# A change to a kernel

A Trainium2 kernel in raw Bass. Each change is traced through the code before it is run; then its result is given, and at the end why.

## The inputs

From the reference program:

~~~python
kernel_name = 'mk_cond_seq_d2_seqx_r4_d69f15'
~~~

The reference program's inputs, by name, type and shape:

~~~text
x: float32 [16, 256, 256]
cond_1024: float32 [16, 256]
condB_cfgscale: float32 [16]
L0_cond_norm_in_w: float32 [256]
L0_cond_pre_w: float32 [256, 256]
L0_cond_harm_w: float32 [256, 16]
L0_cond_harm_b: float32 [256]
L0_cond_style_w: float32 [256, 256]
L0_cond_merge_w: float32 [256, 512]
L0_cond_merge_b: float32 [256]
L0_cond_ffn_w1: float32 [1024, 256]
L0_cond_ffn_b1: float32 [1024]
L0_cond_ffn_w2: float32 [256, 1024]
L0_cond_ffn_b2: float32 [256]
L0_cond_norm_out_w: float32 [256]
L1_cond_W_ada: float32 [256, 256]
L1_cond_b_ada: float32 [256]
L1_cond_ln1_g: float32 [256]
L1_cond_ln1_b: float32 [256]
L1_cond_Wqkv: float32 [3072, 256]
L1_cond_qn_g: float32 [64]
L1_cond_qn_b: float32 [64]
L1_cond_kn_g: float32 [64]
L1_cond_kn_b: float32 [64]
L1_cond_Wout: float32 [256, 1024]
L1_cond_mlp_g: float32 [256]
L1_cond_mlp_b: float32 [256]
L1_cond_Wgate: float32 [8, 256]
L1_cond_fc1s: float32 [8, 1024, 256]
L1_cond_b1s: float32 [8, 1024]
L1_cond_fc2s: float32 [8, 256, 1024]
L1_cond_b2s: float32 [8, 256]
~~~

## The kernel

This version passes the check below. Parts that the changes do not touch are left out, as marked.

~~~python
from contextlib import ExitStack
import numpy as np
import concourse.bass as bass
from concourse import mybir
F32 = mybir.dt.float32
F32R = mybir.dt.float32r
I32 = mybir.dt.int32
U32 = mybir.dt.uint32
ALU = mybir.AluOpType
ACT = mybir.ActivationFunctionType
AX = mybir.AxisListType.X
P = 128
NB, T, D = 16, 256, 256
TT, KT = T // P, D // P
# ... lines 15 to 18 left out
H, HD = 16, 64
HW = H * HD
E, DD = 8, 1024
CAP = TOKENS // E
# ... lines 23 to 26 left out
def live(b):
    return not isinstance(b, int) or 0 <= b < NB
def wait(eng, sem, per, b, n):
    if n <= 0:
        b, n = b - 1, n + per
    if live(b):
        eng.wait_ge(sem, b * per + n)
# ... lines 34 to 46 left out
        self.before = self.base + self.n
# ... lines 48 to 101 left out
def build(nc, a, out):
    top = ExitStack()
    with top:
# ... lines 105 to 108 left out
        banks = [top.enter_context(nc.psum_tensor(f"bank{i}", [P, 512], F32)) for i in range(8)]
# ... lines 110 to 116 left out
        logit = sbuf(top, "logit", [P, TILES, E])
# ... lines 118 to 120 left out
        o_kept = [[nc.dram_tensor(f"kept_o{p}{i}", [P, H // 2 * T], F32).ap() for p in "hl"] for i in range(LATE - 1)]
        out_weights = wo_h, wo_l, o_h, o_l, kept
        landing, center, wgate = sbuf(top, "landing", [P, 4, H // 2 * T]), sbuf(top, "center", [P, P]), sbuf(top, "wgate", [P, KT, E])
# ... lines 124 to 154 left out
def first_block(nc, a, exponent, banks, ident, x1_rows, hbias, cols, target_rows, load_attention, weights, rows_of, out_weights, spent, sbuf, sems):
# ... lines 156 to 160 left out
    with s:
# ... lines 162 to 168 left out
        def part(rows, n):
# ... lines 170 to 172 left out
        raw = part(P, 5632)
        cond_t, silu_t, style_w, ada_w = (part(P, KT * n).rearrange("p (k n) -> p k n", k=KT) for n in (NB, NB, D, D))
        harm, harm_w, harm_b = part(16, T), part(16, D), part(P, D)
        trow, tsq, tss, cfg = part(NB, D + 2), part(NB, D), part(NB, 1), part(NB, 1)
# ... lines 177 to 185 left out
        def high_part(eng, i):
            hi, _, at, n, _, _, arrived = pieces[i]
            eng.wait_ge(arrived, 16)
            nc.scalar.activation(hi[:, :, :].rearrange("p k n -> p (k n)"), raw[:, at:at + n], ACT.Copy).then_inc(hi_done, 1)
# ... lines 190 to 212 left out
        h_h, h_l = (part[:, F1 // P:F1 // P + KT, :] for part in out_weights[2:4])
        hid = sbuf(s, "hid", [P, F1 // P, T])
        hid_h, hid_l = (part[:, 0:F1 // P, :] for part in out_weights[2:4])
# ... lines 216 to 234 left out
        with nc.Block() as block:
# ... lines 236 to 438 left out
            def _(act):
                def gelu(b, g):
# ... lines 441 to 448 left out
                    nc.scalar.activation(hid_h[:, 2 * g:2 * g + 2, :], hid[:, 2 * g:2 * g + 2, :], ACT.Copy).then_inc(hid_hi, 1)
# ... lines 450 to 453 left out
                def weight_high(f):
                    act.wait_ge(centered, f + 1)
                    nc.scalar.activation(wq_h[:, f // 4, f % 4 * 512:(f % 4 + 1) * 512], wq_banks[f][:, :], ACT.Copy).then_inc(wq_hi, 1)
                def step(t):
# ... lines 458 to 477 left out
                    if live(new):
                        wait(act, xn_T, 1, new, 1)
                        wait(act, folded, 1, new - 1, 1)
                        for k in range(KT):
                            last = nc.scalar.activation(xnT[:, k, 0:T], xn_bank[:, k * T:(k + 1) * T], ACT.Copy,
# ... lines 483 to 496 left out
                    if live(far):
                        wait(act, xT_in, 16, far, 16)
                        wait(act, mrg_done, 1, nxt, 1)
                        nc.scalar.activation(xT_h[:, :, :], xT[:, :, :], ACT.Copy).then_inc(xT_hi, 1)
# ... lines 501 to 506 left out
                    if live(far):
                        wait(act, bl_T, 1, far, 1)
                        wait(act, mrg_done, 1, nxt, 1)
                        nc.scalar.activation(bl_h[:, :, :].rearrange("p k t -> p (k t)"), bl_bank[:, :], ACT.Copy).then_inc(bl_hi, 1)
                    if live(now):
                        gelu(now, 1)
                    if live(nxt):
                        wait(act, h_T, 1, nxt, 1)
                        wait(act, h_split, 1, now, 1)
                        for k in range(KT):
                            last = nc.scalar.activation(hT[:, k, :], hn_bank[:, k * T:(k + 1) * T], ACT.Copy,
# ... lines 518 to 531 left out
                    if at(t, NB - 3):
                        act.wait_ge(att_loaded, 80)
                        for k in range(KT):
                            nc.scalar.activation(wq_h[:, k, 2 * HW:], v_raw[:, k, :], ACT.Copy).then_inc(wv_hi, 1)
# ... lines 536 to 754 left out
PAIRS = H // 2
# ... lines 756 to 766 left out
QKC = 4
def pair_at(t, s, lag, odd):
    return (t, s - lag, odd) if s >= lag else (t - 1, s - lag + PAIRS, 1 - odd)
# ... lines 770 to 775 left out
def taken_at(t, s, odd):
    if t == NB:
        return [(t - 1, q, 1 - odd, 1) for q in {0: (PAIRS - 3, PAIRS - 2), 2: (PAIRS - 1,)}.get(s, ())]
    before = (t, s - 1) if s > 0 else (t - 1, PAIRS - 1)
    made = values_at(*before, 0)
    return [(b, q, odd if b == t else 1 - odd, len(made)) for b, q, _ in made[0:1]]
def chunks_at(t, s):
    if s < 0:
        t, s = t - 1, s + PAIRS
# ... lines 785 to 789 left out
def fill_at(t, i):
    if i < 0:
        t, i = t - 1, i + 2 * PAIRS
# ... lines 793 to 800 left out
def attention(nc, exponent, weights, rows_of, banks, ident, x1_rows, hbias, cols, x2_rows, logit, out, a, halves, out_weights, o_kept, o_stored,
# ... lines 802 to 805 left out
    FIRST_HI, FIRST_LO = 4, 1
    wq_h, wq_l, x1, aT, a_h, a_l, stats, moment, var_eps, rstd, norm_sems = rows_of
    x1_in, spread_in, spread_out, normed_x, tr_h, out_h, a_hi, a_lo, x1_out = norm_sems
    s = ExitStack()
    with s:
        x2, x2n = sbuf(s, "x2", [P, TT, D]), sbuf(s, "x2n", [P, TT, D])
        ew_h, ew_l = (sbuf(s, f"ew_{p}", [P, 512], F32R) for p in "hl")
        wc, from_o, parts_of = sbuf(s, "wc", [P, PAIRS, 2 * E], F32R), sbuf(s, "from_o", [2 * E, T]), sbuf(s, "parts_of", [2 * E, E])
        flat = lambda t: t.rearrange("p k n -> p (k n)")
        out_stats, out_moment = sbuf(s, "out_stats", [P, TT, 6]), sbuf(s, "out_moment", [P, TT, 2])
        out_var, out_rstd = sbuf(s, "out_var", [P, TT]), sbuf(s, "out_rstd", [P, TT])
        raw = landing[:, 0:2, :].rearrange("p i (m n) -> p (i m) n", n=512)
        raw_sq = [sbuf(s, f"raw_sq{i}", [P, 512]) for i in range(2)]
        ssq = sbuf(s, "ssq", [P, TT, 2 * H])
        rq, rt = sbuf(s, "rq", [P, TT, 2 * H]), sbuf(s, "rt", [P, 2 * H])
        logs = sbuf(s, "logs", [P, 2 * H])
        qT_h, qT_l, kT_h, kT_l = (sbuf(s, n, [P, 12, T], F32R) for n in ("qT_h", "qT_l", "kT_h", "kT_l"))
        v = [landing[:, 2 + i, :].rearrange("p (t n) -> p t n", t=TT) for i in range(2)]
        shift = sbuf(s, "shift", [P, 4, TT])
        prob = [sbuf(s, f"prob{i}", [P, TT, T]) for i in range(4)]
        pT = [sbuf(s, f"pT{i}", [P, TT, T]) for i in range(4)]
        denom, share = sbuf(s, "denom", [P, 4, TT]), sbuf(s, "share_p", [P, 4, TT])
        proj = sbuf(s, "proj", [P, TT, D])
        x2T = proj
        ew_raw = ew_l[:, :].bitcast(F32)
        tr, chunk_bank, score_bank, pT_bank, o_bank = banks[0], banks[1:3], banks[3:5], banks[5:7], banks[7]
        (x1_again_in, tr_proj, tr_x2, tr_gates, tr_qk, out_proj, out_x2, out_gates, out_qk,
         qk_hi, qk_lo, chunk_done, chunk_out, summed, rooted, seeded, normed, scored, lowest, exped, inverted, shared, pT_done, pT_act, pT_dve,
         pv_done, o_hi, o_lo, x2_done, ew_piece, out_spread, out_root, out_normed, links) = sems(
            s, "x1_again_in tr_proj tr_x2 tr_gates tr_qk out_proj out_x2 out_gates out_qk "
               "qk_hi qk_lo chunk_done chunk_out summed rooted seeded normed scored lowest exped inverted shared pT_done pT_act pT_dve "
# ... lines 837 to 842 stand in the diff
            return isinstance(b, int) and b == NB - 1
        def o_at(q, its):
            return q + 2 * its if q < 2 else q + 2
        def alone(b, q):
# ... lines 847 to 853 stand in the diff
        def o_part(o, q, its, n):
            return o[:, o_at(q, its):o_at(q, its) + n, :].rearrange("p k t -> p (k t)")
        def block_of(parts, j, its):
            e = QK_ORDER[j]
            part = parts[e % QKC // 2]
            at = 4 + 4 * its if e % 2 else 0
            return part[:, at:at + 4, e // QKC * P:(e // QKC + 1) * P]
        def raw_block(j):
            return raw[:, QK_ORDER[j], :].rearrange("p (m n) -> p m n", m=4)
        drained = {"h": out_h, "x2": out_x2, "gates": out_gates, "qk": out_qk}
        def tr_free(eng, t, name, j):
            at = [f[:2] for f in TR_FILLS].index((name, j))
            while True:
                at -= 1
                if at < 0:
                    at, t = at + len(TR_FILLS), t - 1
                    if isinstance(t, int) and t < -3:
                        return
                n, j, _ = TR_FILLS[at]
                b = t + TR_LAG[n]
                if live(b):
                    eng.wait_ge(drained[n], b * TR_PER[n] + j + 1)
                    return
        def steps(step):
            for t in range(-2, NB + 2):
                step(t, t % 2)
        with nc.Block() as block:
            @block.sync
            def _(sp):
                def piece(tensor, b, odd):
                    return tensor[bass.ds((b - odd) * (P // 8), P // 4), :].rearrange("r (c n) -> (r c) n", n=512)
                def load_piece(b, odd):
                    sp.dma_start(ew_raw[:, :], piece(a[("fc1s", "fc2s")[odd]], b, odd)).then_inc(ew_piece, 16)
                def store_piece(b, odd):
                    wait(sp, ew_piece, 32, b, 32)
                    for n, part in enumerate((ew_h, ew_l)):
                        sp.dma_start(piece(halves[odd * 2 + n], b, odd), part[:, :].bitcast(F32)).then_inc(ew_stored, 16)
                def keep_o(b, qs):
                    for q in qs:
                        wait(sp, o_lo, PAIRS, b, q + 2)
                        for n, part in enumerate((o_h, o_l)):
                            sp.dma_start(o_kept[b - LATE_FROM][n][:, q * T:(q + 2) * T],
                                         o_part(part, q, b % 2, 2).bitcast(F32)).then_inc(o_stored, 16)
                def step(t, odd):
                    if t == -1:
                        for q in range(4):
                            sp.dma_start(prob[q][:, :, :], a["woutT"][:, q * T:(q + 1) * T].rearrange("(k p) n -> p k n", p=P)).then_inc(wc_in, 16)
# ... lines 901 to 917 left out
                            wait(sp, x1_again_in, 16, b - 1, 16)
                            sp.wait_ge(x2n_stored, 16 * LATE_FROM)
                        sp.dma_start(x1_of(b)[:, :, :], x1_rows[bass.ds(b * T, T), :].rearrange("(t p) d -> p t d", p=P)).then_inc(x1_again_in, 16)
                    b = t + 3
                    if live(b) and b > 1:
                        wait(sp, tr_h, 1, b - 1, 1)
                        sp.dma_start(x1[:, :, :], x1_rows[bass.ds(b * T, T), :].rearrange("(t p) d -> p t d", p=P)).then_inc(x1_in, 16)
                    if live(t):
                        store_piece(t, odd)
                    if live(t) and live(t + 1):
                        sp.wait_ge(ew_stored, 32 * (t + 1))
                        load_piece(t + 1, 1 - odd)
                    b = t - 1
                    if live(b) and not is_late(b):
                        wait(sp, x2_done, 1, b, 1)
                        sp.dma_start(out[bass.ds(b * T, T), :].rearrange("(t p) d -> p t d", p=P), x2[:, :, :]).then_inc(x2_stored, 16)
                steps(step)
            @block.tensor
            def _(pe):
                def logit_weights():
                    pe.wait_ge(wc_in, WC_IN + 64)
                    for m in range(PAIRS):
                        for k in range(KT):
                            last = nc.tensor.matmul(score_bank[0][:, m * E:(m + 1) * E], prob[m // 2][:, k, m % 2 * P:(m % 2 + 1) * P], wgate[:, k, :],
                                                    start=(k == 0), stop=(k == KT - 1))
                    last.then_inc(wc_made, 1)
                def scores(t, s, odd):
                    if first(t) and s == 0:
                        pe.wait_ge(wc_done, NB + 2)
                    if s == 0:
# ... lines 948 to 960 stand in the diff
                def transposes(b, q):
                    wait(pe, pT_act, PAIRS, b, q)
                    wait(pe, pT_dve, PAIRS, b, q)
                    for side in range(2):
                        wait(pe, shared, H, b, 2 * q + side + 1)
                        for m in range(TT):
                            for n in range(TT):
                                last = nc.tensor.transpose(pT_bank[side][:, m * T + n * P:m * T + (n + 1) * P],
                                                           prob[q % 2 * 2 + side][:, n, m * P:(m + 1) * P], ident[:, :])
                        last.then_inc(pT_done, 1)
# ... lines 971 to 979 stand in the diff
                        for side in range(2):
                            h = 2 * q + side
                            last = nc.tensor.matmul(values_bank(b, q)[side * HD:(side + 1) * HD, :], v[its][:, m, h * HD:(h + 1) * HD],
                                                    pT[q % 2 * 2 + side][:, m, :], start=(m == 0), stop=(m == TT - 1))
                    last.then_inc(pv_done, 1)
                def project(b, n, its):
                    wait(pe, o_lo, PAIRS, b, PAIRS)
                    wait(pe, chunk_out, 12, b + 2, 7 + n)
                    if first(b):
                        pe.wait_ge(wo_lo, FIRST_LO + 4)
                    product(nc, chunk_bank[n][:, 0:D], lambda k: (o_h[:, o_at(k, its), n * P:(n + 1) * P], o_l[:, o_at(k, its), n * P:(n + 1) * P]),
                            lambda k: (wo_h[:, k, :], wo_l[:, k, :]), range(HW // P)).then_inc(tr_proj, 1)
                def logits_of(b, half, its):
                    wait(pe, o_lo, PAIRS, b, 4 * half + 4)
# ... lines 994 to 1005 stand in the diff
                def chunk(b, j):
                    n, c = CHUNKS[j]
                    if j == 0:
                        wait(pe, a_hi, 1, b, 1)
                        wait(pe, a_lo, 1, b, 1)
                    wait(pe, chunk_out, 12, b, j - 1)
                    if j in (8, 9):
                        wait(pe, out_proj, TT, b - 2, j - 7)
                    product(nc, chunk_bank[j % 2][:, :],
                            lambda k: (a_h[:, k, n * P:(n + 1) * P], a_l[:, k, n * P:(n + 1) * P]),
                            lambda k: (wq_h[:, k, c * 512:(c + 1) * 512], wq_l[:, k, c * 512:(c + 1) * 512]),
                            range(KT)).then_inc(chunk_done, 1)
                def fill(t, i):
                    b, name, j = fill_at(t, i)
                    if name is None or not live(b) or name == "h" and first(b):
                        return
                    if name == "h":
                        wait(pe, normed_x, TT, b, TT)
                    if name == "qk":
                        wait(pe, normed, 8, b, j + 1)
                    if name == "x2" and is_late(b):
                        wait(pe, x1_again_in, 16, b, 16)
                    elif name == "x2":
                        wait(pe, x2_done, 1, b, 1)
                    if name == "gates":
                        wait(pe, out_x2, 1, b, 1)
                        if is_late(b):
# ... lines 1033 to 1038 stand in the diff
                        for k in range(KT):
                            for n in range(TT):
                                last = nc.tensor.transpose(tr[:, k * T + n * P:k * T + (n + 1) * P], x1[:, n, k * P:(k + 1) * P], ident[:, :])
                        last.then_inc(tr_h, 1)
                    if name == "qk":
                        for m in range(4):
                            last = nc.tensor.transpose(tr[:, m * P:(m + 1) * P], raw_block(j)[:, m, :], ident[:, :])
                        last.then_inc(tr_qk, 1)
                    if name == "x2":
                        for k in range(KT):
                            for n in range(TT):
                                last = nc.tensor.transpose(tr[:, k * T + n * P:k * T + (n + 1) * P], x1_of(b)[:, n, k * P:(k + 1) * P], ident[:, :])
                        last.then_inc(tr_x2, 1)
                    if name == "gates":
                        for n in range(TT):
                            for k in range(KT):
                                last = nc.tensor.matmul(tr[:, n * E:(n + 1) * E], x2T[:, k, n * P:(n + 1) * P], wgate[:, k, :],
                                                        start=(k == 0), stop=(k == KT - 1 and not is_late(b)))
                            if is_late(b):
                                last = nc.tensor.matmul(tr[:, n * E:(n + 1) * E], from_o[:, n * P:(n + 1) * P], parts_of[:, :], start=False, stop=True)
                        last.then_inc(tr_gates, 1)
                def finish(t, its):
                    values(t - 1, PAIRS - 2, its)
                    transposes(t - 1, PAIRS - 1)
                    logits_of(t - 1, 0, its)
                    values(t - 1, PAIRS - 1, its)
                    logits_of(t - 1, 1, its)
                    fill(t, 3)
                def step(t, odd):
                    if isinstance(t, int) and t == NB:
                        finish(t, 1 - odd)
                        return
                    for s in range(PAIRS):
                        b, q, _ = pair_at(t, s, 1, odd)
                        if live(t):
                            scores(t, s, odd)
                        if live(b):
                            transposes(b, q)
                        fill(t, 2 * s)
                        for c, j in chunks_at(t, s):
                            if live(c):
                                chunk(c, j)
                        if t == -1 and s == 2:
                            logit_weights()
                        if not closing(t):
                            if s in PROJ_PAIRS and live(t - 1) and not is_late(t - 1):
                                project(t - 1, PROJ_PAIRS.index(s), 1 - odd)
                            if s == LATE_PAIR[False] and live(t - 1) and is_late(t - 1):
                                logits_of(t - 1, 0, 1 - odd)
                                logits_of(t - 1, 1, 1 - odd)
                            fill(t, 2 * s + 1)
                        for b, q, its in values_at(t, s, odd):
                            if live(b):
                                values(b, q, its)
                        if closing(t):
                            if s == LATE_PAIR[True]:
                                logits_of(t - 1, 0, 1 - odd)
                                logits_of(t - 1, 1, 1 - odd)
                            fill(t, 2 * s + 1)
                steps(step)
            @block.scalar
            def _(act):
                def exps(t, s, sides):
                    for side in sides:
                        at = s % 2 * 2 + side
# ... lines 1104 to 1110 stand in the diff
                    wait(act, rooted, 2 * TT, b, 2 * n + 1)
                    nc.scalar.activation(logs[:, :], ssq[:, n, :], ACT.Ln).then_inc(seeded, 1)
                    wait(act, seeded, 2 * TT, b, 2 * n + 1)
                    wait(act, normed, 8, b - 1, (n + 1) * QKC)
                    nc.scalar.activation(rq[:, n, :], logs[:, :], ACT.Exp, scale=-0.5).then_inc(seeded, 1)
                def empty(b, name, j, its):
                    if name is None or not live(b) or name == "h" and first(b):
                        return
                    if name == "h":
                        wait(act, tr_h, 1, b, 1)
                        wait(act, a_lo, 1, b - 1, 1)
                        for k in range(KT):
                            last = nc.scalar.activation(aT[:, k, :], tr[:, k * T:(k + 1) * T], ACT.Identity,
                                                        bias=hbias[:, k, bass.ds(b, 1)], scale=cols[:, LN1_G + k:LN1_G + k + 1])
                        last.then_inc(out_h, 1)
                    if name == "qk":
                        wait(act, tr_qk, 8, b, j + 1)
                        g = QN_G if QK_ORDER[j] % QKC < 2 else KN_G
                        nc.scalar.activation(raw_block(j), tr[:, :].rearrange("p (m n) -> p m n", m=4), ACT.Identity,
                                             bias=cols[:, g + 1:g + 2], scale=cols[:, g:g + 1]).then_inc(out_qk, 1)
                    if name == "x2":
                        wait(act, tr_x2, 1, b, 1)
                        if is_late(b):
                            wait(act, tr_gates, 1, b - 1, 1)
                        nc.scalar.activation(x2T[:, :, :].rearrange("p k n -> p (k n)"), tr[:, :], ACT.Copy).then_inc(out_x2, 1)
                    if name == "gates":
                        wait(act, tr_gates, 1, b, 1)
                        nc.scalar.activation(logit[:, bass.ds(b * TT, TT), :], tr[:, 0:TT * E].rearrange("p (n e) -> p n e", n=TT), ACT.Copy).then_inc(out_gates, 1)
                def projected(b, n):
                    wait(act, tr_proj, TT, b, n + 1)
                    wait(act, tr_gates, 1, b - 1, 1)
                    nc.scalar.activation(proj[:, n, :], chunk_bank[n][:, 0:D], ACT.Copy).then_inc(out_proj, 1)
# ... lines 1143 to 1149 stand in the diff
                    if c < QKC:
                        e = n * QKC + c
                        wait(act, qk_lo, 8, b - 1, QK_ORDER.index(e) + 1)
                        nc.scalar.activation(raw[:, e, :], chunk_bank[j % 2][:, :], ACT.Copy)
                        wait(act, summed, 8, b, e - 1)
                        nc.scalar.activation(raw_sq[e % 2][:, :], chunk_bank[j % 2][:, :], ACT.Square).then_inc(chunk_out, 1)
                    else:
                        wait(act, pv_done, PAIRS, b - 2, PAIRS)
                        if isinstance(b, int) and b == 1:
                            act.wait_ge(wo_lo, FIRST_LO + 4)
                        nc.scalar.activation(v[1 - odd][:, n, (c - QKC) * 512:(c - QKC + 1) * 512], chunk_bank[j % 2][:, :], ACT.Copy).then_inc(chunk_out, 1)
                def high_parts(t, s, js, odd):
                    for j in js:
                        if live(t + 1) and HIGH_PAIR[j] == s:
                            if t == -1 and j == 0:
                                act.wait_ge(x1_out, 16 * NB)
                            wait(act, out_qk, 8, t + 1, j + 1)
                            nc.scalar.activation(block_of((qT_h, kT_h), j, 1 - odd), raw_block(j), ACT.Copy).then_inc(qk_hi, 1)
                def step(t, odd):
                    for s in range(PAIRS):
                        if not closing(t) and not closing(t - 1):
                            if s - 1 in PROJ_PAIRS and live(t - 1) and not is_late(t - 1):
                                projected(t - 1, PROJ_PAIRS.index(s - 1))
                            if s - 1 == LATE_PAIR[False] and live(t - 1) and is_late(t - 1):
                                logits_out(t - 1)
                            empty(*fill_at(t, 2 * s - 1), 1 - odd)
                        for b, q, its, n in taken_at(t, s, odd):
                            if live(b):
                                wait(act, pv_done, PAIRS, b, q + n)
                                if q in (0, 2):
# ... lines 1180 to 1183 left out
                                nc.scalar.activation(o_part(o_h, q, its, n), result_of(b, q, n), ACT.Copy).then_inc(o_hi, n)
                        if closing(t) and s - 1 == LATE_PAIR[True] or closing(t - 1) and s == 2:
                            logits_out(t - 1)
                        if closing(t) or closing(t - 1):
# ... lines 1188 to 1191 left out
                        late = t == LAST_NEAR[0] and s == PAIRS - 1
# ... lines 1193 to 1199 left out
                        if live(b):
                            wait(act, pT_done, H, b, 2 * q + 1)
                            wait(act, pv_done, PAIRS, b, q - 1)
                            nc.scalar.activation(pT[q % 2 * 2][:, :, :].rearrange("p m n -> p (m n)"), pT_bank[0][:, :], ACT.Copy).then_inc(pT_act, 1)
# ... lines 1204 to 1210 left out
                        for q in range(4):
                            if t == -1 and s == WOUT_HIGH_PAIR[q]:
                                nc.scalar.activation(flat(wo_h[:, :, :])[:, q * 512:(q + 1) * 512], flat(o_raw)[:, q * 512:(q + 1) * 512], ACT.Copy).then_inc(wo_hi, 1)
                        if live(t) and s == PIECE_PAIRS[0]:
                            wait(act, ew_piece, 32, t, 16)
                            wait(act, ew_stored, 32, t - 1, 32)
                            nc.scalar.activation(ew_h[:, :], ew_raw[:, :], ACT.Copy).then_inc(ew_piece, 8)
                steps(step)
            @block.gpsimd
            def _(pool):
                def norm(b, i):
                    for n in range(TT):
                        c = i - NORM_SLOT[n]
                        if live(b) and 0 <= c < QKC:
# ... lines 1225 to 1227 left out
                            part, c = raw[:, e, :].rearrange("p (h d) -> p h d", h=8), e % QKC
                            nc.gpsimd.tensor_tensor(part, part, rq[:, n, c * 8:(c + 1) * 8].unsqueeze(2).to_broadcast([P, 8, HD]), ALU.mult).then_inc(normed, 1)
# ... lines 1230 to 1235 left out
                def divide(t, s, side):
                    at = s % 2 * 2 + side
                    wait(pool, inverted, H, t, 2 * s + side + 1)
                    nc.gpsimd.tensor_tensor(prob[at][:, :, :], prob[at][:, :, :], share[:, at, :].unsqueeze(2).to_broadcast([P, TT, T]),
                                            ALU.mult).then_inc(shared, 1)
                def step(t, odd):
                    far, new, old = t + 2, t + 1, t - 1
                    for s in range(PAIRS):
# ... lines 1244 to 1252 left out
                        if live(old) and not is_late(old) and s == X2_PAIR:
                            wait(pool, out_proj, TT, old, TT)
# ... lines 1255 to 1269 left out
            def _(dve):
# ... lines 1271 to 1293 left out
                    if live(next_) and 0 <= k < TT:
                        link.note(nc.vector.bn_aggr(moment[:, k, :], stats[:, k, :]))
                    if live(next_) and k == TT:
                        link.settle()
                        nc.vector.tensor_scalar(var_eps[:, :], moment[:, :, 1], LN_EPS, None, ALU.add).then_inc(spread_in, 1)
                    k = spot if i == APPLY_SLOT else -1
                    if live(next_) and 0 <= k < TT:
                        wait(dve, spread_out, 1, next_, 1)
                        nc.vector.tensor_scalar(x1[:, k, :], x1[:, k, :], moment[:, k, 0:1], rstd[:, k:k + 1], ALU.subtract, ALU.mult).then_inc(normed_x, 1)
                def out_norm(t, s, part):
                    if s == OUT_STATS_PAIR and live(t - 1) and not is_late(t - 1):
                        if part < TT:
                            wait(dve, x2_done, 1, t - 1, 1)
                            link.note(nc.vector.bn_stats(out_stats[:, part, :], x2[:, part, :]))
                        elif part == TT:
                            link.settle()
                        elif part <= 2 * TT:
                            n = part - TT - 1
                            link.note(nc.vector.bn_aggr(out_moment[:, n, :], out_stats[:, n, :]))
                        else:
                            link.settle()
                            nc.vector.tensor_scalar(out_var[:, :], out_moment[:, :, 1], LN_EPS, None, ALU.add).then_inc(out_spread, 1)
                    if s == OUT_APPLY_PAIR and live(t - 2) and not is_late(t - 2) and part < TT:
                        wait(dve, out_root, 1, t - 2, 1)
                        wait(dve, x2n_stored, 16, t - 3, 16)
                        nc.vector.tensor_scalar(x2n[:, part, :], x2[:, part, :], out_moment[:, part, 0:1], out_rstd[:, part:part + 1],
                                                ALU.subtract, ALU.mult).then_inc(out_normed, 1)
                def total(b, j):
                    n, c = CHUNKS[j]
                    if live(b) and c < QKC:
                        wait(dve, chunk_out, 12, b, j + 1)
# ... lines 1325 to 1331 stand in the diff
                    wait(dve, shared, H, t, 2 * s + side - 3)
                    nc.vector.reciprocal(share[:, at, :], denom[:, at, :]).then_inc(inverted, 1)
                def logit_weights():
                    made = score_bank[0][:, 0:PAIRS * E].rearrange("p (k e) -> p k e", e=E)
                    dve.wait_ge(wc_made, NB + 1)
                    link(nc.vector.tensor_copy(wc[:, :, 0:E], made))
                    nc.vector.tensor_tensor(wc[:, :, E:2 * E], made, wc[:, :, 0:E].bitcast(F32), ALU.subtract).then_inc(wc_done, 1)
                    nc.vector.tensor_tensor(parts_of[:, :], ident[0:2 * E, 0:E], ident[0:2 * E, E:2 * E], ALU.add).then_inc(wc_done, 1)
                def step(t, odd):
                    far = t + 2
# ... lines 1342 to 1348 stand in the diff
                            if live(b):
                                wait(dve, o_hi, PAIRS, b, q + n)
                                nc.vector.tensor_tensor(o_part(o_l, q, its, n), result_of(b, q, n), o_part(o_h, q, its, n).bitcast(F32), ALU.subtract).then_inc(o_lo, n)
                        if live(t):
                            invert(t, s, 0)
                        b, q, _ = pair_at(t, s, 1, odd)
                        if live(b):
# ... lines 1356 to 1361 stand in the diff
                            out_norm(t, s, part)
                        if before:
                            total(*before[0])
                        chains(t, i, 2)
                        if live(t + 3) and i == LN_SLOT:
# ... lines 1367 to 1372 stand in the diff
                        for spot in range(3, SPOTS):
                            chains(t, i, spot)
                        if before:
                            total(*before[1])
                        chains(t, i + 1, 0)
                        if live(far) and not first(far) and s == SPLIT_PAIR:
                            wait(dve, out_h, 1, far, 1)
                            wait(dve, chunk_done, 12, far - 1, 12)
                            nc.vector.tensor_copy(a_h[:, :, :], aT[:, :, :]).then_inc(a_hi, 1)
                        for spot in range(1, SPOTS):
                            chains(t, i + 1, spot)
                        if t == -1 and s == 2:
                            logit_weights()
                        for j in range(8):
                            if t == -1 and LOW_PLACE[j][0] == s:
                                dve.wait_ge(qk_hi, j + 1)
                                nc.vector.tensor_tensor(block_of((qT_l, kT_l), j, 1 - odd), raw_block(j),
                                                        block_of((qT_h, kT_h), j, 1 - odd).bitcast(F32), ALU.subtract).then_inc(qk_lo, 1)
                        if t == -1 and s >= PAIRS - 4:
                            q = s - PAIRS + 4
                            dve.wait_ge(wo_hi, FIRST_HI + q + 1)
                            nc.vector.tensor_tensor(flat(wo_l[:, :, :])[:, q * 512:(q + 1) * 512], flat(o_raw)[:, q * 512:(q + 1) * 512],
                                                    flat(wo_h[:, :, :])[:, q * 512:(q + 1) * 512].bitcast(F32), ALU.subtract).then_inc(wo_lo, 1)
                        if live(t) and s == PIECE_PAIRS[1]:
                            wait(dve, ew_piece, 32, t, 24)
                            wait(dve, ew_stored, 32, t - 1, 32)
                            nc.vector.tensor_tensor(ew_l[:, :], ew_raw[:, :], ew_h[:, :].bitcast(F32), ALU.subtract).then_inc(ew_piece, 8)
                steps(step)
LATE_STEPS = [2] * 12 + [0] * 3
TAKEN_IN, SPREAD_IN, NORMED_IN = {4: 1, 8: 2, 12: 3}, {5: 1, 9: 2, 13: 3}, {1: 0, 7: 1, 11: 2}
def experts(nc, a, exponent, landing, halves, banks, ident, cols, x1_rows, x2_rows, logit, out, stored, out_weights, o_kept, o_stored,
# ... lines 1404 to 1407 left out
    with s:
# ... lines 1409 to 1411 left out
        gates = sbuf(s, "gates", [P, TILES, E])
        gate_h, gate_l = (sbuf(s, f"gate_{p}", [P, TILES, E], F32R) for p in "hl")
        low, high = (sbuf(s, f"slot_{n}", [P, TILES, E], I32) for n in ("low", "high"))
        b1 = sbuf(s, "b1", [P, E * G2])
        w1_h, w1_l = ([sbuf(s, f"ew1_{p}{i}", [P, KT, DD], F32R) for i in range(2)] for p in "hl")
        w2_h, w2_l = ([sbuf(s, f"ew2_{p}{i}", [P, G2, D], F32R) for i in range(2)] for p in "hl")
        b2 = sbuf(s, "eb2", [P, E, D])
# ... lines 1419 to 1424 left out
        def idle_products(n, bank=7, at=0):
# ... lines 1426 to 1434 left out
        with ExitStack() as u:
# ... lines 1436 to 1447 left out
            side = sbuf(u, "side", [P, 5])
# ... lines 1449 to 1452 left out
            above_b, tied_b = (sbuf(u, n, [P, TILES, E], mybir.dt.bfloat16) for n in ("above_b", "tied_b"))
            mask_count = sbuf(u, "mask_count", [P, 4], F32R)
            ahead = sbuf(u, "ahead", [P, 3, P], F32R)
            tied_in, above_at, tied_at = (sbuf(u, n, [P, TILES, E]) for n in ("tied_in", "above_at", "tied_at"))
            slot_i = sbuf(u, "slot_i", [P, TILES, E], I32)
            flat = lambda t: t[:, :, :].rearrange("p t e -> p (t e)")
            (loaded, centred, exped, gated, tr_gates, counted, totalled, found, spread_found, masked, masks_out, ranked,
# ... lines 1460 to 1471 left out
            signed, tried = exped, gated
            round_banks = banks[1], banks[3]
            with nc.Block() as block:
                @block.sync
                def _(sp):
# ... lines 1477 to 1482 left out
                    def load_late_o(i):
                        for part, kept in zip(late_o[i], o_kept[LATE_ORDER[i] - LATE_FROM]):
                            sp.dma_start(part.rearrange("p k n -> p (k n)").bitcast(F32), kept).then_inc(late_in[i], 16)
# ... lines 1486 to 1495 left out
                    sp.dma_start(b2[:, :, :], a["b2s"].unsqueeze(0).to_broadcast([P, E, D])).then_inc(b2_in, 16)
# ... lines 1497 to 1516 left out
                def _(act):
                    def row(tiles, i):
                        return tiles[i // TT][:, i % TT, :]
                    def take(i):
                        act.wait_ge(late_made, NB + i + 1)
                        nc.scalar.activation(row(late_x, i), late_bank(i), ACT.Copy, accum_out=late_sum[:, i:i + 1]).then_inc(late_taken, 1)
                    def spread_of(i):
                        act.wait_ge(late_taken, NB + i + 1)
                        nc.scalar.activation(late_mean[:, i:i + 1], late_sum[:, i:i + 1], ACT.Copy, scale=-1.0 / D).then_inc(late_centred, 1)
# ... lines 1526 to 1533 left out
                    nc.scalar.activation(gates[:, :, :], gates[:, :, :], ACT.Exp).then_inc(exped, 1)
# ... lines 1535 to 1599 left out
                def _(dve):
                    link = Links(dve, links)
                    vec = nc.vector
                    wide = lambda t: t[:, :].unsqueeze(2).to_broadcast([P, TILES, E])
# ... lines 1604 to 1608 left out
                    vec.memset(side[:, 0:4], 1.0)
                    vec.memset(side[:, 4:5], -1.0)
# ... lines 1611 to 1613 left out
                    link(vec.reduce_max(peak[:, :], logit[:, :, :], AX))
                    vec.tensor_tensor(gates[:, :, :], logit[:, :, :], wide(peak), ALU.subtract).then_inc(centred, 1)
                    dve.wait_ge(exped, 1)
                    link(vec.tensor_reduce(denom[:, :], gates[:, :, :], AX, ALU.add))
# ... lines 1618 to 1641 left out
                    for n in range(DIGITS):
# ... lines 1643 to 1661 left out
                        link.note(vec.tensor_reduce(prefix[:, :], passed[:, :], AX, ALU.max))
# ... lines 1663 to 1668 left out
                        if n != HIGH_DIGITS - 1:
                            vec.scalar_tensor_tensor(trial[:, :], side[:, :], prefix[:, 0:1], units[:, :], ALU.mult, ALU.add).then_inc(tried, 1)
# ... lines 1671 to 1677 left out
                    for mask, test in ((tied_b, ALU.is_equal), (above_b, ALU.is_gt)):
                        vec.tensor_tensor(mask[:, :, :], gates[:, :, :], banks[2][:, 0:E].unsqueeze(1).to_broadcast([P, TILES, E]), test).then_inc(masks_out, 1)
# ... lines 1680 to 1711 left out
        def there(e):
            return not isinstance(e, int) or 0 <= e < E
# ... lines 1714 to 1720 left out
        def steps(step):
            for t in range(-3, E):
                step(t, t % 2)
        def final(e):
            return isinstance(e, int) and e == E - 1
# ... lines 1726 to 1731 left out
        with nc.Block() as block:
# ... lines 1733 to 1807 left out
            def _(act):
                def step(t, odd):
                    new = t + 1
                    if there(t):
                        act.wait_ge(b1_in, 16)
                        for m in range(G2):
# ... lines 1814 to 1819 left out
                            nc.scalar.activation(hid_h[:, m, :], hid[:, m, :], ACT.Copy).then_inc(hid_hi, 1)
                    if there(t) and there(new) and not first(t):
                        act.wait_ge(raw_in, t * 32 + (0 if final(new) else 16))
                        for q in range(4):
                            nc.scalar.activation(piece(w2_h[1 - odd], q), w2_raw[1 - odd][:, q * 512:(q + 1) * 512], ACT.Copy).then_inc(w_hi, 1)
# ... lines 1825 to 1831 left out
                    if there(t) and there(later):
                        act.wait_ge(raw_in, t * 32 + 16)
                        for q in range(4):
                            nc.scalar.activation(piece(w1_h[odd], q), w1_raw[odd][:, q * 512:(q + 1) * 512], ACT.Copy).then_inc(w_hi, 1)
                steps(step)
            @block.gpsimd
            def _(pool):
# ... lines 1839 to 1866 left out
                pool.wait_ge(scattered, 16 * CC * E)
            @block.vector
            def _(dve):
# ... lines 1870 to 1886 left out
                def step(t, odd):
# ... lines 1888 to 1910 left out
                    if there(later):
# ... lines 1912 to 1916 left out
                        link(vec.tensor_reduce(fields[:, :, :].rearrange("p f c -> p (f c)"), picked[:, :, :], AX, ALU.add))
# ... lines 1918 to 1943 left out
def tables():
    r = np.arange(P)
    t = [r[:, None] < r[None, :], r[:, None] % E == r[None, :] % E, r[:, None] % 32 == r[None, :] % 32,
         (r[:, None] % E == r[None, :] % E) & (r[:, None] < r[None, :])]
# ... lines 1948 to 1953 left out
def laid_out(v):
# ... lines 1955 to 1967 left out
    return {
# ... lines 1969 to 1977 left out
        "tables": tables(), "counts": counts(), "b1s": c(f("L1_cond_b1s").reshape(E * G2, P).T), "b2s": c(f("L1_cond_b2s")),
        "fc1s": c(f("L1_cond_fc1s").transpose(0, 2, 1).reshape(E, KT, P, DD).transpose(0, 2, 1, 3).reshape(E * P, KT * DD)),
        "fc2s": c(f("L1_cond_fc2s").transpose(0, 2, 1).reshape(E, G2, P, D).transpose(0, 2, 1, 3).reshape(E * P, G2 * D)),
# ... lines 1981 to 1998 left out
~~~

## The check

Each version is built for the chip and then run in the instruction-level simulator with its race detector on. The run must end, and the outputs must be finite and agree with the reference within bounds. A version can fail by a data race, a semaphore race, a deadlock, NaN or inf, wrong values, a read of memory that it has not written, or a refusal by the build. The simulator fills memory that was never written with NaN and refuses most reads of bytes that still belong to an earlier tile. The race detector takes semaphore waits and drains, with what follows from them, as order. Queue order serves between TensorE's matmuls and transposes, except in the row-tile case below; on another engine it does not order a compute instruction's write after an earlier compute instruction's read, whatever the distance. It also counts as data races, when nothing orders them, two engines on one PSUM bank and 32-partition quadrant, reads included; two matmuls from different row tiles of one tiling mode into one bank and quadrant; and two Pool instructions in which different Q7 cores both read or both write the same 16 partitions, the cores being counted from each operand's start partition. A wait on an engine's compute instruction covers its earlier compute instructions. Most reads of SBUF or PSUM bytes last written under another tensor's name are refused, padding included.

## Change 1, to the kernel above

~~~diff
--- before.py
+++ after.py
@@ -837,6 +837,10 @@
                "pv_done o_hi o_lo x2_done ew_piece out_spread out_root out_normed att_links")
         def first(b):
             return isinstance(b, int) and b == 0
+        def scores_in(t, s):
+            return chunk_bank if closing(t) and s % 2 else score_bank
+        def logits_bank(b):
+            return tr if b >= NB - 2 else chunk_bank[0]
         def x1_of(b):
             return x2n if is_late(b) and (b - LATE_FROM) % 2 else x2
         def closing(b):
@@ -847,7 +851,7 @@
             return (b, q) >= (NB - 2, PAIRS - 2)
         def values_bank(b, q):
             if alone(b, q):
-                return (o_bank if q % 2 else chunk_bank[1])[:, 0:T]
+                return o_bank[:, 0:T]
             return o_bank[:, q % 2 * T:(q % 2 + 1) * T]
         def result_of(b, q, n):
             return values_bank(b, q) if n == 1 else o_bank[:, :]
@@ -948,13 +952,19 @@
                         wait(pe, qk_lo, 8, t, 6)
                     if s == 4:
                         wait(pe, qk_lo, 8, t, 8)
-                    wait(pe, exped, H, t, 2 * s)
+                    if closing(t) and s == 1:
+                        wait(pe, chunk_out, 12, t, 12)
+                        wait(pe, out_proj, TT, t - 2, TT)
+                    elif closing(t) and s > 1:
+                        wait(pe, exped, H, t, 2 * s - 2)
+                    else:
+                        wait(pe, exped, H, t, 2 * s)
                     at = s if s < 4 else s + 4 * odd
                     for n in range(TT):
                         for i, (q, k) in enumerate(((qT_h, kT_h), (qT_h, kT_l), (qT_l, kT_h))):
                             for side in range(2):
                                 r = slice(side * HD, (side + 1) * HD)
-                                mm = nc.tensor.matmul(score_bank[side][:, n * T:(n + 1) * T], q[r, at, n * P:(n + 1) * P],
+                                mm = nc.tensor.matmul(scores_in(t, s)[side][:, n * T:(n + 1) * T], q[r, at, n * P:(n + 1) * P],
                                                       k[r, at, :], start=(i == 0), stop=(i == 2))
                                 if n == TT - 1 and i == 2:
                                     mm.then_inc(scored, 1)
@@ -971,9 +981,7 @@
                 def values(b, q, its):
                     wait(pe, pT_act, PAIRS, b, q + 1)
                     wait(pe, pT_dve, PAIRS, b, q + 1)
-                    wait(pe, o_lo, PAIRS, b, q - 1 if alone(b, q) else q - q % 2)
-                    if (b, q) == (NB - 2, PAIRS - 2):
-                        wait(pe, chunk_out, 12, NB - 1, 12)
+                    wait(pe, o_lo, PAIRS, b, q if alone(b, q) else q - q % 2)
                     if q == 0:
                         wait(pe, chunk_out, 12, b, 12)
                     for m in range(TT):
@@ -994,12 +1002,13 @@
                     if half == 0:
                         if live(b + 2):
                             wait(pe, chunk_out, 12, b + 2, 7)
+                        elif closing(b):
+                            wait(pe, out_x2, 1, b, 1)
                         else:
-                            wait(pe, chunk_out, 12, NB - 1, 12)
-                            wait(pe, out_proj, TT, b - 1, TT)
+                            wait(pe, out_gates, 1, b - 1, 1)
                     for k in range(4 * half, 4 * half + 4):
                         for n, part in enumerate((o_h, o_l)):
-                            last = nc.tensor.matmul(chunk_bank[0][0:2 * E, 0:T], wc[:, k, :], part[:, o_at(k, its), :],
+                            last = nc.tensor.matmul(logits_bank(b)[0:2 * E, 0:T], wc[:, k, :], part[:, o_at(k, its), :],
                                                     start=(k == 0 and n == 0), stop=(k == PAIRS - 1 and n == 1))
                     if half == 1:
                         last.then_inc(tr_proj, TT)
@@ -1033,6 +1042,8 @@
                             wait(pe, out_proj, TT, b, TT)
                     if (t, i) in CLOSING_FILLS:
                         wait(pe, out_gates, 1, b - 1, 1)
+                        if b == NB - 2:
+                            wait(pe, out_proj, TT, b, TT)
                     else:
                         tr_free(pe, t, name, j)
                     if name == "h":
@@ -1104,7 +1115,7 @@
                         wait(act, lowest, H, t, 2 * s + side + 1)
                         wait(act, pT_done, H, t, 2 * s + side - 3)
                         for n in range(TT):
-                            last = nc.scalar.activation(prob[at][:, n, :], score_bank[side][:, n * T:(n + 1) * T], ACT.Exp,
+                            last = nc.scalar.activation(prob[at][:, n, :], scores_in(t, s)[side][:, n * T:(n + 1) * T], ACT.Exp,
                                                         bias=shift[:, at, n:n + 1], scale=-1.0, accum_out=denom[:, at, n:n + 1])
                         last.then_inc(exped, 1)
                 def seeds(b, n):
@@ -1143,7 +1154,7 @@
                 def logits_out(b):
                     wait(act, tr_proj, TT, b, TT)
                     wait(act, tr_gates, 1, b - 1, 1)
-                    nc.scalar.activation(from_o[:, :], chunk_bank[0][0:2 * E, 0:T], ACT.Copy).then_inc(out_proj, TT)
+                    nc.scalar.activation(from_o[:, :], logits_bank(b)[0:2 * E, 0:T], ACT.Copy).then_inc(out_proj, TT)
                 def chunk(b, j, odd):
                     n, c = CHUNKS[j]
                     wait(act, chunk_done, 12, b, j + 1)
@@ -1325,7 +1336,7 @@
                         nc.vector.tensor_reduce(ssq[:, n, c * 8:(c + 1) * 8], raw_sq[c % 2][:, :].rearrange("p (h d) -> p h d", h=8), AX, ALU.add).then_inc(summed, 1)
                 def lowest_of(t, s, side):
                     wait(dve, scored, H, t, 2 * s + side + 1)
-                    nc.vector.tensor_reduce(shift[:, s % 2 * 2 + side, :], score_bank[side][:, :].rearrange("p (n m) -> p n m", n=TT), AX, ALU.min).then_inc(lowest, 1)
+                    nc.vector.tensor_reduce(shift[:, s % 2 * 2 + side, :], scores_in(t, s)[side][:, :].rearrange("p (n m) -> p n m", n=TT), AX, ALU.min).then_inc(lowest, 1)
                 def invert(t, s, side):
                     at = s % 2 * 2 + side
                     wait(dve, exped, H, t, 2 * s + side + 1)
@@ -1342,7 +1353,7 @@
                     for s in range(PAIRS):
                         i = 2 * s
                         before = chunks_at(t, s - 1)
-                        if live(t):
+                        if live(t) and (not closing(t) or s == 0):
                             lowest_of(t, s, 0)
                             lowest_of(t, s, 1)
                         for b, q, its, n in taken_at(t, s, odd):
@@ -1356,6 +1367,8 @@
                             wait(dve, pT_done, H, b, 2 * q + 2)
                             wait(dve, pv_done, PAIRS, b, q - 1)
                             nc.vector.tensor_copy(pT[q % 2 * 2 + 1][:, :, :].rearrange("p m n -> p (m n)"), pT_bank[1][:, :]).then_inc(pT_dve, 1)
+                        if closing(t) and s + 1 < PAIRS:
+                            lowest_of(t, s + 1, 0)
                         chains(t, i, 0)
                         chains(t, i, 1)
                         for part in range(TT + 1):
@@ -1367,6 +1380,8 @@
                             link.settle()
                         if live(t):
                             invert(t, s, 1)
+                        if closing(t) and s + 1 < PAIRS:
+                            lowest_of(t, s + 1, 1)
                         if s == OUT_STATS_PAIR:
                             for part in range(TT + 1, 2 * TT + 2):
                                 out_norm(t, s, part)
~~~

### Trace

1. The hunks, in order.
- `scores_in` selects chunk_bank (banks 1, 2) for odd s of block 15, else score_bank (banks 3, 4). `logits_bank` selects tr (bank 0) for blocks 14 and 15.
- `values_bank`: every "alone" pair goes to `o_bank[:, 0:T]` (bank 7).
- `scores`: new waits when closing (s = 1: chunk_out, out_proj; s > 1: exped 2s-2), new destination.
- `values`: waits o_lo at q; the chunk_out wait for (14, 6) is gone.
- `logits_of`: waits out_x2(15) or out_gates(13); destination `logits_bank`.
- `fill`: in CLOSING_FILLS, block 14 also waits out_proj(14).
- `exps`, `logits_out`, `lowest_of`: read the new banks.
- DVE `step`: at t = 15, `lowest_of` for s+1 moves into step s, side 0 after the pT copy, side 1 after `invert(t, s, 1)`.

2. Bank 7. Alone pairs are (14,6), (14,7) and all of 15. (14,6) waits o_lo 14*8+6 = 118, so both halves holding pairs 4 and 5 are out. (14,7) waits 119, so pair 6 is out. (15,0) has n = 0, and `wait` turns it into block 14, n = 8, i.e. 120. (15,7) waits 127. Each o_lo follows o_hi (`wait(dve, o_hi, PAIRS, b, q + n)`), so both the ACT and DVE reads precede the next PE write. The result must be taken with n = 1, else `result_of` returns the whole bank. `taken_at` at t = 16 gives 1; for t = 15 `values_at` is not printed, but the old code already kept these pairs in two banks, which only n = 1 could read. Data order closes on `wait(pe, o_lo, PAIRS, b, q if alone(b, q) ...)`.

3. Can those stricter waits deadlock? `finish` computes (15,6) first, so the lag is two pairs: (14,6) at t = 15 s = 0, (14,7) at s = 1. (14,7) needs the taking of pair 6, which ACT and DVE do at s = 1. In DVE step 1 that comes before `lowest_of(t, 2, 0)`, and ACT takes before its later work. At t = 16, (15,6) needs pair 5; both engines take 5 and then 6 at s = 0, so 5 is released before 6 is waited for. (15,7) needs pair 6, also s = 0. No cycle.

4. Banks 1 and 2 at s = 1. Earlier users: chunks of block 15, the projections of 13. `wait(pe, chunk_out, 12, t, 12)` asks 15*12+12 = 192, all chunks read by ACT. `wait(pe, out_proj, TT, t - 2, TT)` asks 28, block 13 read. Values of (14,6) no longer use bank 2, and logits of 14 and 15 no longer use bank 1. Values of (14,6) and the logits of 14 would have collided; `values_bank` and `logits_bank` close that. Side 0 and side 1 are different row tiles (rows 0-63, 64-127), but they write different banks, as in score_bank.

5. Reuse for s > 1. s = 2 writes banks 3, 4, last read by pair 0; exped 2 covers both sides of pair 0, and each exps waits `lowest`, so the DVE reads are covered too. s = 3 writes banks 1, 2 and waits exped 4: pairs 0 and 1. s = 7 waits 12: pairs 0 to 5, including pair 5. Count 2s-2 is right for a two-pair rotation.

6. SBUF that the old stricter wait protected. `shift[s % 2 * 2 + side]` is written by lowest(s) and read by exps(s-2). lowest(s) waits scored(s), which follows exped 2s-2, so exps(s-2) is complete. For s = 1 the previous reader is exps(14,7); scores(15,0) waited `exped, H, 15, 0`, i.e. block 14's 16. `denom` and `prob`: exps waits `pT_done, 2s+side-3`, transposes wait `shared`, Pool waits `inverted`, which follows the reciprocal. `share` is held by the wait on shared in `invert`. None depended on the removed order.

7. DVE reordering and deadlock. At s = 0, DVE runs lowest(0,0), lowest(0,1), invert(0,0), pT copy of (14,7), then lowest(1,0). That needs PE at scores(15,1), so PE must finish step 0: transposes(14,7), fills, values(14,6). values needs o_lo 118, already signalled at this point of DVE. The scores wait needs chunk_out 192. Could a last chunk on ACT need a `summed` that DVE produces only later in step 0 (`total(*before[0])`)? Only Q/K chunks wait on summed. `high_parts` at t = 14 copies all eight Q/K blocks of 15 in steps s of t = 14, after out_qk, tr_qk and normed, which use the sums. So the Q/K chunks were summed earlier; what can be left is V, which waits only pv_done(13) and chunk_done. The old code asked for chunk_out 192 at values(14,6), which sits even earlier on PE. Closed.

8. Middle trip, s = 4. DVE after the pT copy of pair 3 waits for scores(5). PE in step 4 needs: transposes(15,3), from inversions of step 3; values(15,2), from pT copies done by step 3, and o_lo of pair 1, taken at DVE step 4 before this wait; scores(5) itself needs exped 8, pairs 0-3. ACT's exps(4,1) needs lowest(4,1), now issued at the end of step 3. invert(4,1) follows afterwards and nothing earlier on PE needs it: shared for pair 4 is asked in step 5's transposes, after scores(5). Last trip: `s + 1 < PAIRS` stops at lowest(7), once each. `lowest` counts still rise side by side.

9. Bank 0, block 14. PE writes logits at s = LATE_PAIR[True] after out_gates(13), and ACT reads them in `logits_out`. The next fill must wait out_proj(14); the added line does so when that fill is in CLOSING_FILLS. Would the wait stand before `logits_of(14)` and block PE? The positions are in lines left out. If x2(14) comes directly after the logits, ACT reaches logits_out at its step s+1 with only pv_done of PE's step s ahead of it, and PE issues `values` before the logits when closing. ACT's exps(s,1) ahead of that needs lowest(s,1), done in DVE step s-1. So that placement runs. LATE_PAIR[True] = 1 would block on o_lo 120, but would have blocked the old order as well, since DVE then opened step 2 with lowest(2).

10. Bank 0, block 15. `wait(pe, out_x2, 1, b, 1)` asks 16: x2(15) drained. x2(15), if a closing fill, waited out_gates(14), so gates(14) is drained too. `finish` prints only fill(16, 3), which takes gates(15), so x2(15) is issued by t = 15; on the ordinary pattern ACT empties it by s = 0 of t = 16, ahead of s = 2 where it takes pair 7. ACT's s = 0 takes need values(15,6), issued before the logits. gates(15) waits `out_proj, TT, b, TT`, so logits are read before the matmuls with start=True clear bits in bank 0. ACT's closing empties themselves are left out.

11. Legality. `tr[0:2 * E, 0:T]` is 16 partitions by 256 fp32, inside one 2 KiB bank; the Trainium skill's PSUM page gives one bank per matmul output and clears bits over the whole bank with first_mm, and no other group is open in bank 0 meanwhile. The page also raises a collision for any two engines on one bank and quadrant: DVE on banks 1, 2 for s+1 runs beside ACT on banks 3, 4 for s, so they are apart. No SBUF is added.

12. Weighing. No printed line gives a race or cycle. The riskiest new access is the logits of 14 and 15 in tr; it is held by out_gates(13), out_x2(15) and the added out_proj(14) wait, with the fill positions unseen. The matching pair of waits (block 14 before its x2, block 15 after) fits one consistent order. The forecast is a pass, with a deadlock or a bank 0 race as what remains.

Verdict before the run: it passes the check (chance of passing: 77 in 100).

### Result

The version passed the check. It also gave the right result on a Trainium2 chip.

## Why change 1 passed

A near version failed with a data race:

~~~text
PsumBankConflict: PSUM bank conflict (core 0): PE WRITE(bank7) and the earlier DVE READ(bank7) both use PSUM bank 7, partitions 0-31, and nothing orders them: the earlier instruction is DVE instruction #1650 and engine PE is only synchronized with DVE instructions through #1648.
Prior Instruction I-20146 : DVE TensorTensor wait:S[o_hi]>=119 out=[dt.float32r@kept_set+8704:[[9216, 128], [1, 256]]] in=[dt.float32@bank7_set:[[512, 128], [1, 256]], dt.float32@kept_set+6144:[[9216, 128], [1, 256]]] op=AluOpType.subtract  update:S[o_lo]++1
[cut]
~~~

From that version to this one:

~~~diff
--- before.py
+++ after.py
@@ -851,4 +851,6 @@
             return (b, q) >= (NB - 2, PAIRS - 2)
         def values_bank(b, q):
+            if alone(b, q):
+                return o_bank[:, 0:T]
             return o_bank[:, q % 2 * T:(q % 2 + 1) * T]
         def result_of(b, q, n):
@@ -980,5 +982,5 @@
                     wait(pe, pT_act, PAIRS, b, q + 1)
                     wait(pe, pT_dve, PAIRS, b, q + 1)
-                    wait(pe, o_lo, PAIRS, b, q - 1 if alone(b, q) else q - q % 2)
+                    wait(pe, o_lo, PAIRS, b, q if alone(b, q) else q - q % 2)
                     if q == 0:
                         wait(pe, chunk_out, 12, b, 12)
~~~

The easiest break was bank 7. The kernel before the change alternated the closing pairs: `(o_bank if q % 2 else chunk_bank[1])[:, 0:T]`, so from (14,7) on waiting for `o_lo` at `q - 1` was enough: pair q's bank had last held pair q - 2. Now every closing pair lands in `o_bank`, directly behind its predecessor. The line that keeps this right is `wait(pe, o_lo, PAIRS, b, q if alone(b, q) else q - q % 2)`. For (14,7) it asks 14*8+7 = 119, the count after pair 6 has been taken. `o_lo` follows `o_hi`, so ACT's copy is covered as well as DVE's subtract.

The near version kept `q - 1 if alone(b, q)` there, which is 118. Its message names a DVE TensorTensor waiting `S[o_hi]>=119`, that is 112 + 6 + 1, the taking of (14,6), which reads bank 7 and then raises `o_lo`. PE was synchronized only through #1648, and the read is #1650. The PE write is likely `values(14, 7)`; the message does not name its pair. The rule, from the check and the message, is that two engines on one PSUM bank and quadrant need an order, reads included. The PSUM page states the same bank × quadrant rule for the chip.

The trace in hindsight. The forecast was right. Step 2 decided it: it recounts 118, 119, 120 and 127 and ties the bank 7 reuse to the changed `o_lo` wait, which is the place where the near version failed. Step 3 rests partly on the unprinted body of `values_at` for the two-pair lag. Steps 9 and 10 rest on the unprinted `CLOSING_FILLS`, `LATE_PAIR` and ACT's closing empties. The pass settles their open doubts for the simulator: no deadlock from the moved `lowest_of` calls or the added `out_proj` wait, and no bank 0 conflict. The chip gave the right result in its run.

To carry over. When results that alternated between two PSUM banks are moved into the same quadrants of one, and each is still read on its own, recount the release wait for each write: it must cover the last reader of the immediately preceding result on any engine, even where the columns differ.
